# Reordered normalisation and transpose prologue, and a read-add-store path for the last two output blocks

A Trainium2 kernel in raw Bass for eight cores, reviewed for correctness before it was run.

## The reference

~~~python
import numpy as np
import jax
import jax.numpy as jnp
def _softmax(x, axis=-1):
    return jax.nn.softmax(x, axis=axis)
def _gelu(x):
    return jax.nn.gelu(x, approximate=True)
def _silu(x):
    return jax.nn.silu(x)
def _sigmoid(x):
    return jax.nn.sigmoid(x)
def _layernorm(x, axis=-1, eps=1e-5):
    m = jnp.mean(x, axis=axis, keepdims=True)
    v = jnp.var(x, axis=axis, keepdims=True)
    return (x - m) / jnp.sqrt(v + eps)
def _scatter_add(tgt, idx, src, axis=0):
    return tgt.at[idx].add(src)
def _segment_sum(src, seg, n):
    return jax.ops.segment_sum(src, seg, n)
kernel_name = 'mk_prb_d1_jaxref_2048_968005'
def setup_inputs(seed: int = 0):
    np.random.seed(seed)
    _w = jnp.asarray
    def _L0_attn_setup():
        import jax, jax.numpy as jnp
        import numpy as np
        HIDDEN = 2048
        INTER = 4096
        KCONV = 4096
        DT_RANK = 128
        SSM_N = 16
        B_SZ, SEQ = (2, 4096)
        key = jax.random.key(seed)
        ks = jax.random.split(key, 8)
        s = 0.02
        return {'hidden_states': jax.random.normal(ks[0], (B_SZ, SEQ, HIDDEN), jnp.float32), 'W_in': jax.random.normal(ks[1], (2 * INTER, HIDDEN), jnp.float32) * s, 'conv_w': jax.random.normal(ks[2], (INTER, KCONV), jnp.float32) * s, 'W_x': jax.random.normal(ks[3], (DT_RANK + 2 * SSM_N, INTER), jnp.float32) * s, 'W_dt': jax.random.normal(ks[4], (INTER, DT_RANK), jnp.float32) * s, 'b_dt': jax.random.normal(ks[5], (INTER,), jnp.float32) * s, 'D': jnp.ones((INTER,), jnp.float32), 'W_out': jax.random.normal(ks[6], (HIDDEN, INTER), jnp.float32) * s}
    _L0_attn_in = _L0_attn_setup()
    def _L0_ffn_setup():
        import jax, jax.numpy as jnp
        import numpy as np
        B, P = (32, 256)
        DIMS = [2048, 4096, 4096, 2048]
        key = jax.random.key(seed)
        ks = jax.random.split(key, 7)
        def lin(k, fan_out, fan_in):
            s = 1.0 / np.sqrt(fan_in)
            return jax.random.uniform(k, (fan_out, fan_in), jnp.float32, -s, s)
        return {'classifier_input': jax.random.normal(ks[0], (B, P, DIMS[0]), jnp.float32), 'W1': lin(ks[1], DIMS[1], DIMS[0]), 'b1': jax.random.uniform(ks[2], (DIMS[1],), jnp.float32, -0.02, 0.02), 'W2': lin(ks[3], DIMS[2], DIMS[1]), 'b2': jax.random.uniform(ks[4], (DIMS[2],), jnp.float32, -0.02, 0.02), 'W3': lin(ks[5], DIMS[3], DIMS[2]), 'b3': jax.random.uniform(ks[6], (DIMS[3],), jnp.float32, -0.02, 0.02)}
    _L0_ffn_in = _L0_ffn_setup()
    _d = {
        "L0_attn_hidden_states": _L0_attn_in["hidden_states"],
        "L0_attn_W_in": _L0_attn_in["W_in"],
        "L0_attn_conv_w": _L0_attn_in["conv_w"],
        "L0_attn_W_x": _L0_attn_in["W_x"],
        "L0_attn_W_dt": _L0_attn_in["W_dt"],
        "L0_attn_b_dt": _L0_attn_in["b_dt"],
        "L0_attn_D": _L0_attn_in["D"],
        "L0_attn_W_out": _L0_attn_in["W_out"],
        "L0_ffn_W1": _L0_ffn_in["W1"],
        "L0_ffn_b1": _L0_ffn_in["b1"],
        "L0_ffn_W2": _L0_ffn_in["W2"],
        "L0_ffn_b2": _L0_ffn_in["b2"],
        "L0_ffn_W3": _L0_ffn_in["W3"],
        "L0_ffn_b3": _L0_ffn_in["b3"],
    }
    _x0 = _d["L0_attn_hidden_states"]
    _d["L0_attn_hidden_states"] = jax.random.normal(jax.random.fold_in(jax.random.key(seed), 1), (1, 8192, 2048), dtype=_x0.dtype)
    del _x0
    return _d
def reference(L0_attn_hidden_states, L0_attn_W_in, L0_attn_conv_w, L0_attn_W_x, L0_attn_W_dt, L0_attn_b_dt, L0_attn_D, L0_attn_W_out, L0_ffn_W1, L0_ffn_b1, L0_ffn_W2, L0_ffn_b2, L0_ffn_W3, L0_ffn_b3):
    def _L0_attn_ref(hidden_states, W_in, conv_w, W_x, W_dt, b_dt, D, W_out):
        import jax, jax.numpy as jnp
        import numpy as np
        HIDDEN = 2048
        INTER = 4096
        KCONV = 4096
        DT_RANK = 128
        SSM_N = 16
        B_SZ, SEQ = (2, 4096)
        xz = jnp.einsum('bsh,ih->bsi', hidden_states, W_in)
        x, z = jnp.split(xz, 2, axis=-1)
        x = jnp.einsum('bsk,ik->bsi', x, conv_w)
        x_proj = jnp.einsum('bsi,pi->bsp', x, W_x)
        delta_raw = x_proj[..., :DT_RANK]
        B = x_proj[..., DT_RANK:DT_RANK + SSM_N]
        C = x_proj[..., DT_RANK + SSM_N:]
        delta = jax.nn.softplus(jnp.einsum('bsr,ir->bsi', delta_raw, W_dt))
        y = x * D
        z = jax.nn.silu(z)
        return jnp.einsum('bsi,hi->bsh', y * z, W_out)
    def _L0_ffn_ref(classifier_input, W1, b1, W2, b2, W3, b3):
        import jax, jax.numpy as jnp
        import numpy as np
        B, P = (32, 256)
        DIMS = [2048, 4096, 4096, 2048]
        x = classifier_input
        x = jax.nn.relu(jnp.einsum('bpd,hd->bph', x, W1) + b1)
        x = jax.nn.relu(jnp.einsum('bpd,hd->bph', x, W2) + b2)
        out = jnp.einsum('bpd,od->bpo', x, W3) + b3
        return out
    x = L0_attn_hidden_states
    xn = _layernorm(x, axis=-1)
    x = x + _L0_attn_ref(xn, L0_attn_W_in, L0_attn_conv_w, L0_attn_W_x, L0_attn_W_dt, L0_attn_b_dt, L0_attn_D, L0_attn_W_out) + _L0_ffn_ref(xn, L0_ffn_W1, L0_ffn_b1, L0_ffn_W2, L0_ffn_b2, L0_ffn_W3, L0_ffn_b3)
    return x
~~~

## The kernel before

This version passed the check below.

~~~python
import numpy as np
import ml_dtypes
from contextlib import ExitStack
import concourse.bass as bass
import concourse.mybir as mybir
from concourse.bass_utils import run_bass_kernel_spmd
F32 = mybir.dt.float32
F16 = mybir.dt.float16
BF16 = mybir.dt.bfloat16
AF = mybir.ActivationFunctionType
ALU = mybir.AluOpType
HID = 2048
INTER = 4096
SEQ = 8192
N_CORES = 8
TC = SEQ // N_CORES
NT = TC // 128
TH = 512
NPAIR = 16
NCH = 4
CW = 256
NRING = 7
BLK = {"11": 0, "22": 1, "12": 2, "21": 3}
FM = [
    dict(w="WX", nk=8, kind="copy", dst="X1S", src=None),
    dict(w="WZ", nk=8, kind="silu", dst="ZS", src=None),
    dict(w="W1", nk=8, kind="relu", bcol=0, dst="H1S", src=None),
    dict(w="WC", nk=16, kind="gate", dst="GS", src="X1S"),
    dict(w="W2", nk=16, kind="relu", bcol=32, dst="H2S", src="H1S"),
]
TM = [
    dict(w="WO", src="GS"),
    dict(w="W3", src="H2S"),
]
class Ctr:
    def __init__(self, name):
        self.name = name
        self.v = 0
        self.h = None
class Line:
    def __init__(self):
        self.ops = []
        self.met = {}
    def need(self, *toks):
        for t in toks:
            if t is None:
                continue
            c, v = t
            if self.met.get(c, 0) < v:
                self.met[c] = v
                self.ops.append(lambda e, c=c, v=v: e.wait_ge(c.h, v))
    def do(self, fn, c=None, n=1):
        if c is None:
            self.ops.append(fn)
            return None
        c.v += n
        self.ops.append(lambda e: fn(e).then_inc(c.h, n))
        return (c, c.v)
def build_program():
    nc = bass.Bass("TRN2", target_bir_lowering=False)
    dram = {}
    def din(name, shape, dt):
        dram[name] = nc.dram_tensor(name, shape, dt, kind="ExternalInput")
    din("X", [TC, HID], F32)
    for st in FM:
        din(st["w"], [128, NPAIR * 4 * st["nk"] * 128], F16)
    for st in TM:
        din(st["w"], [128, NCH * 4 * 16 * CW], F16)
    din("CONST", [128, 97], F32)
    din("IDH", [128, 128], BF16)
    din("BB3", [128, HID], F32)
    dram["OUT"] = nc.dram_tensor("OUT", [TC, HID], F32, kind="ExternalOutput")
    for name in ("X1S", "ZS", "H1S", "GS", "H2S"):
        dram[name] = nc.dram_tensor(name, [128, 4 * 16 * TH], BF16, kind="Internal")
    sp, pool, pe, dve, act = Line(), Line(), Line(), Line(), Line()
    ctrs = []
    def ctr(name):
        c = Ctr(name)
        ctrs.append(c)
        return c
    c_pe, c_act, c_dve, c_pool = ctr("pe"), ctr("act"), ctr("dve"), ctr("pool")
    c_wr = [ctr(f"wr{i}") for i in range(12)]
    c_wo = [ctr(f"wo{i}") for i in range(9)]
    c_xl = [ctr(f"xl{i}") for i in range(NT)]
    c_k = [ctr(f"k{i}") for i in range(2)]
    c_st = [ctr(f"st{i}") for i in range(3)]
    c_zl = [ctr(f"zl{i}") for i in range(3)]
    c_fl = [ctr(f"fl{i}") for i in range(7)]
    c_hl = [ctr(f"hl{i}") for i in range(4)]
    c_bx = [ctr(f"bx{i}") for i in range(2)]
    c_b3 = ctr("b3")
    c_rs = [ctr(f"rs{i}") for i in range(NRING)]
    with ExitStack() as ctx:
        def sb(name, cols, dt):
            return ctx.enter_context(nc.sbuf_tensor(name, [128, cols], dt))
        sF = sb("sF", 7 * 8192, BF16)
        sW = sb("sW", 9 * 4096, F16)
        sM = sb("sM", 5120, F32)
        sST = sb("sST", NT * 32, F32)
        sCN = sb("sCN", 97, F32)
        sID = sb("sID", 128, BF16)
        ps = [ctx.enter_context(nc.psum_tensor(f"ps{b}", [128, 512], F32)) for b in range(8)]
        for c in ctrs:
            c.h = ctx.enter_context(nc.semaphore(c.name))
        def f_at(slot, dt=BF16, lo=0, n=8192):
            ap = sF[:, slot * 8192 + lo:slot * 8192 + lo + n]
            return ap if dt == BF16 else ap.bitcast(dt)
        def f_f32(slot, half):
            return sF[:, slot * 8192 + half * 4096:slot * 8192 + (half + 1) * 4096].bitcast(F32)
        def e_buf(i):
            return sM[:, i * 512:(i + 1) * 512]
        def fbuf(i):
            return sM[:, 1024 + i * 512:1024 + (i + 1) * 512]
        def stg(i, q=None):
            ap = sM[:, 2048 + i * 1024:2048 + (i + 1) * 1024].bitcast(BF16)
            return ap if q is None else ap[:, q * 512:(q + 1) * 512]
        def ring(i):
            return sM[:, 1024 + i * 512:1024 + (i + 1) * 512]
        def b3_at(half):
            c0 = 1024 + NRING * 512 + half * CW
            return sM[:, c0:c0 + CW].unsqueeze(1).broadcast_to([128, 2, CW])
        def by_tiles(ap):
            return ap.rearrange("p (b i) -> p b i", b=2)
        tk_cn = act.do(lambda e: e.dma_start(sCN[:], dram["CONST"][:]), c_k[0], 16)
        tk_id = act.do(lambda e: e.dma_start(sID[:], dram["IDH"][:]), c_k[1], 16)
        def xt(j):
            if j < 6:
                return f_f32(4 + j // 2, j % 2)
            return sW[:, (j - 2) * 4096:(j - 1) * 4096].bitcast(F32)
        def xtm(j):
            return sM[:, (j % 4) * 1024:(j % 4 + 1) * 1024].bitcast(BF16)
        tk_x = {}
        tk_norm = {}
        def load_x(j):
            tk_x[j] = sp.do(lambda e: e.dma_start(xt(j), dram["X"][j * 128:(j + 1) * 128, :]),
                            c_xl[j], 16)
        pairs = [(si, p) for si in range(len(FM)) for p in range(NPAIR)]
        NG = len(pairs)
        gran = [None] * 18
        tk_wr = {}
        raw_at = {}
        def raw_base(g):
            nk = FM[pairs[g][0]]["nk"]
            return (g % 6) * 4096 if nk == 8 else ((g - 48) % 3) * 8192
        holder = [None] * 12
        next_w = [0]
        def load_ready(upto, ahead):
            while next_w[0] < min(NG, upto + 1 + ahead):
                g = next_w[0]
                n4 = 4 * FM[pairs[g][0]]["nk"] * 128
                places = range(raw_base(g) // 2048, (raw_base(g) + n4) // 2048)
                if any(holder[x] is not None and holder[x] > upto for x in places):
                    return
                load_w(g)
                for x in places:
                    holder[x] = g
                next_w[0] += 1
        def load_w(g):
            si, p = pairs[g]
            st = FM[si]
            nk = st["nk"]
            n = nk * 128
            base = raw_base(g)
            raw_at[g] = base
            g0, gn = base // 2048, 4 * n // 2048
            ci = 2 * (base // 4096)
            toks = [None, None]
            for a in ((1, 0) if g == 0 else (0, 1)):
                sp.need(*[gran[x] for x in range(g0 + a * gn // 2, g0 + (a + 1) * gn // 2)])
                c0 = (p * 4 + 2 * a) * n
                toks[a] = sp.do(
                    lambda e, a=a, c0=c0, base=base, n=n, w=st["w"]:
                    e.dma_start(sW[:, base + 2 * a * n:base + (2 * a + 2) * n],
                                dram[w][:, c0:c0 + 2 * n]),
                    c_wr[ci + a], 16)
            tk_wr[g] = toks
        def w_at(g, m):
            n = FM[pairs[g][0]]["nk"] * 128
            if m in (3, 7, 6, 4):
                c0 = raw_at[g] + {3: 0, 7: 1, 6: 2, 4: 3}[m] * n
            else:
                c0 = 24576 + (g % 2) * 6144 + {5: 0, 2: 1, 1: 2}[m] * 2048
            return c0, n
        tk_w = {}
        def w_op(line, c, out, a, b, sub):
            return line.do(lambda e: e.tensor_tensor(out, a, b, ALU.subtract if sub else ALU.add), c)
        def w_sum(g, m):
            c0, n = w_at(g, m)
            raw = [sW[:, raw_at[g] + i * n:raw_at[g] + (i + 1) * n] for i in range(4)]
            out = sW[:, c0:c0 + n]
            a, b, sub = {5: (0, 1, False), 2: (2, 3, False), 1: (0, 3, False),
                         6: (2, 0, True), 7: (1, 3, True)}[m]
            dve.need(tk_wr[g][0] if m == 5 else None, tk_wr[g][1] if m != 5 else None)
            if m in (5, 2, 1):
                dve.need(gran[c0 // 2048])
            else:
                dve.need(tk_w[(g, {6: 2, 7: 5}[m])], tk_w[(g, 1)])
            tk_w[(g, m)] = w_op(dve, c_dve, out, raw[a], raw[b], sub)
        form = {}
        form_tok = {}
        rawblk = {}
        def f_sum(si, m, out, a, b, sub, dt, nchunk, n, toks):
            got = []
            w = n // nchunk
            for i in range(nchunk):
                dve.need(*toks)
                o, x, y = (v[:, i * w:(i + 1) * w] for v in (out, a, b))
                got.append(w_op(dve, c_dve, o, x, y, sub))
            form[(si, m)] = out
            form_tok[(si, m)] = got
        tk_pe = {}
        def product(key, si, m, bank, g, extra):
            st = FM[si]
            nk = st["nk"]
            c0, _ = w_at(g, m)
            rhs = form[(si, m)]
            ftok = form_tok[(si, m)]
            per = nk // len(ftok)
            if m in (3, 4):
                pe.need(tk_wr[g][0 if m == 3 else 1])
            else:
                pe.need(tk_w[(g, m)])
            pe.need(*extra)
            first = m in (5, 2, 1)
            for k in range(nk):
                if k % per == 0:
                    pe.need(ftok[k // per])
                last = k == nk - 1
                def mm(e, k=k, st0=(first and k == 0), last=last):
                    return e.matmul(ps[bank][:], sW[:, c0 + k * 128:c0 + (k + 1) * 128],
                                    rhs[:, k * TH:(k + 1) * TH], start=st0, stop=last,
                                    skip_group_check=True)
                tk = pe.do(mm, c_pe if last else None)
            tk_pe[key] = tk
        for j in range(NT):
            load_x(j)
        load_ready(-1, 4)
        tk_rstd, tk_evac, bank_tok = {}, {}, {}
        EVB = [4, 5, 6, 7]
        evac_of = {}
        ev_n = [0]
        def stats_dve(j):
            sbase = j * 32
            dve.need(tk_x[j])
            for q in range(4):
                t = dve.do(lambda e, q=q: e.bn_stats(sST[:, sbase + q * 6:sbase + q * 6 + 6],
                                                     xt(j)[:, q * 512:(q + 1) * 512]), c_dve)
            dve.need(t)
            return dve.do(lambda e: e.bn_aggr(sST[:, sbase + 24:sbase + 26],
                                              sST[:, sbase:sbase + 24]), c_dve)
        def rstd_act(j, tok):
            sbase = j * 32
            act.need(tok, tk_cn)
            t = act.do(lambda e: e.activation(sST[:, sbase + 26:sbase + 27], sST[:, sbase + 25:sbase + 26],
                                              AF.Ln, bias=sCN[:, 96:97], scale=1.0), c_act)
            act.need(t)
            tk_rstd[j] = act.do(lambda e: e.activation(sST[:, sbase + 27:sbase + 28],
                                                       sST[:, sbase + 26:sbase + 27],
                                                       AF.Exp, bias=0.0, scale=-0.5), c_act)
        def norm(j, line, c):
            sbase = j * 32
            line.need(tk_rstd[j], tk_x[j])
            if j >= 4:
                line.need(tk_tr[j - 4])
            tk_norm[j] = line.do(lambda e: e.tensor_scalar(
                xtm(j), xt(j), sST[:, sbase + 24:sbase + 25], sST[:, sbase + 27:sbase + 28],
                ALU.subtract, ALU.mult), c)
        def negmean_dve(j):
            sbase = j * 32
            dve.need(tok_a[j])
            tk_neg[j] = dve.do(lambda e: e.tensor_scalar(
                sST[:, sbase + 29:sbase + 30], sST[:, sbase + 24:sbase + 25], -1.0, None, ALU.mult), c_dve)
        def nmr_act(j):
            sbase = j * 32
            act.need(tk_rstd[j], tk_neg[j])
            tk_nmr[j] = act.do(lambda e: e.activation(
                sST[:, sbase + 28:sbase + 29], sST[:, sbase + 29:sbase + 30], AF.Copy, bias=0.0,
                scale=sST[:, sbase + 27:sbase + 28]), c_act)
        def norm_act(j):
            sbase = j * 32
            act.need(tk_nmr[j], tk_x[j])
            if j >= 4:
                act.need(tk_tr[j - 4])
            tk_norm[j] = act.do(lambda e: e.activation(
                xtm(j), xt(j), AF.Identity, bias=sST[:, sbase + 28:sbase + 29],
                scale=sST[:, sbase + 27:sbase + 28]), c_act)
        tok_a = {}
        tk_nmr = {}
        tk_neg = {}
        tk_tr = {}
        tr_tok = {}
        def transposes(j):
            pe.need(tk_norm[j], tk_id)
            for q in ((0, 1) if j < 4 else (1, 0)):
                b = EVB[ev_n[0] % 4]
                pe.need(bank_tok.get(b))
                view = ps[b][:].bitcast(BF16)
                for kk in range(8):
                    k = q * 8 + kk
                    tok = pe.do(lambda e, k=k, kk=kk, view=view: e.transpose(
                        view[:, kk * 128:(kk + 1) * 128],
                        xtm(j)[:, k * 128:(k + 1) * 128], sID[:]), c_pe if kk == 7 else None)
                tr_tok[(j, q)] = (b, tok)
                ev_n[0] += 1
            tk_tr[j] = tok
        XN = {"22": (0, 0), "11": (0, 4096), "12": (2, 0), "21": (2, 4096)}
        def evac_tr(j, q, line):
            b, tok = tr_tok[(j, q)]
            blk = f"{q + 1}{j // 4 + 1}"
            s, lo = XN[blk]
            dst = f_at(s, F16, lo, 4096).rearrange("p (k t) -> p k t", k=8)[:, :, (j % 4) * 128:(j % 4 + 1) * 128]
            src = ps[b][:].bitcast(BF16).rearrange("p (k t) -> p k t", k=8)
            if line is dve:
                dve.need(tok)
                t = dve.do(lambda e: e.tensor_copy(dst, src), c_dve)
            else:
                act.need(tok)
                t = act.do(lambda e: e.activation(dst, src, AF.Copy, bias=0.0, scale=1.0), c_act)
            bank_tok[b] = evac_of[(j, q)] = t
            tk_evac.setdefault(blk, []).append(t)
        xn = {b: f_at(s, F16, lo, 4096) for b, (s, lo) in XN.items()}
        OUT1, OUT3, OUT4 = f_at(3, F16, 0, 4096), f_at(1, F16, 0, 4096), f_at(1, F16, 4096, 4096)
        def by_tile(ap, t):
            return ap.rearrange("p (k t) -> p k t", k=8)[:, :, t * 128:(t + 1) * 128]
        def tile_form(m, t):
            out, a, b, sub = {1: (OUT1, "11", "22", False), 3: (OUT3, "12", "22", True)}[m]
            dve.need(evac_of[(t, 0)] if m == 1 else evac_of[(t + 4, 0)], evac_of[(t + 4, 1)])
            tok = w_op(dve, c_dve, by_tile(out, t), by_tile(xn[a], t), by_tile(xn[b], t), sub)
            form[(0, m)], form_tok[(0, m)] = out, [tok]
        def S(j):
            tok_a[j] = stats_dve(j)
        def N(j):
            norm(j, dve, c_dve)
        def N_act(j):
            nmr_act(j)
            norm_act(j)
        def R(j):
            rstd_act(j, tok_a[j])
        def E(j, q, line=act):
            evac_tr(j, q, line)
        S(0)
        R(0)
        S(1)
        R(1)
        N(0)
        transposes(0)
        S(2)
        negmean_dve(2)
        N(1)
        transposes(1)
        E(0, 0)
        E(0, 1)
        R(2)
        N_act(2)
        transposes(2)
        S(3)
        R(3)
        E(1, 0)
        E(1, 1)
        S(4)
        negmean_dve(4)
        N(3)
        transposes(3)
        R(4)
        N_act(4)
        S(5)
        E(2, 0)
        E(2, 1)
        transposes(4)
        R(5)
        E(3, 0)
        E(3, 1)
        S(6)
        N(5)
        transposes(5)
        R(6)
        E(4, 1)
        E(4, 0)
        S(7)
        N(6)
        E(5, 1)
        R(7)
        E(5, 0, dve)
        transposes(6)
        w_sum(0, 2)
        for si in range(3):
            form[(si, 2)], form_tok[(si, 2)] = xn["11"], [tk_evac["11"][-1]]
        product((0, 2), 0, 2, 1, 0, [])
        N(7)
        transposes(7)
        E(6, 1)
        E(7, 1)
        gran[8] = gran[9] = tk_norm[6]
        gran[10] = gran[11] = tk_norm[7]
        load_ready(-1, 5)
        w_sum(0, 5)
        w_sum(1, 2)
        E(6, 0, dve)
        w_sum(1, 5)
        for si in range(3):
            form[(si, 5)], form_tok[(si, 5)] = xn["22"], [tk_evac["22"][-1]]
        E(7, 0, dve)
        for t in range(4):
            tile_form(1, t)
        w_sum(0, 1)
        product((0, 5), 0, 5, 0, 0, [])
        product((1, 2), 0, 2, 4, 1, [bank_tok[4]])
        product((1, 5), 0, 5, 3, 1, [])
        for t in range(4):
            tile_form(3, t)
        def early_forms():
            f_sum(0, 4, OUT4, xn["21"], xn["11"], True, F16, 2, 4096, [tk_evac["21"][-1], tk_evac["11"][-1]])
        def late_forms():
            f_sum(0, 6, xn["12"], xn["12"], xn["11"], False, F16, 2, 4096,
                  [form_tok[(0, 3)][-1], tk_evac["12"][-1]])
            f_sum(0, 7, xn["21"], xn["21"], xn["22"], False, F16, 2, 4096, [form_tok[(0, 4)][-1]])
            for si in (1, 2):
                for m in (1, 3, 4, 6, 7):
                    form[(si, m)], form_tok[(si, m)] = form[(0, m)], form_tok[(0, m)]
        tk_xc = {}
        def x_copy(j):
            rows = slice(j * 128, (j + 1) * 128)
            tk_xc[j] = act.do(lambda e: e.dma_start(dram["OUT"][rows, :], dram["X"][rows, :]), c_bx[j % 2], 16)
        tk_s2, tk_d, tk_e, tk_c22, tk_c11 = {}, {}, {}, {}, {}
        tk_o = {}
        tk_store = {}
        tk_z = {}
        stored = {}
        bank_a, bank_b, bank_c = {}, {}, {}
        def banks(g):
            s = g % 2
            return 3 * s, 3 * s + 1, 3 * s + 2
        def snap_b(g):
            _, b, _ = banks(g)
            act.need(tk_pe[(g, 2)], tk_c11.get(g - 2), tk_o.get((g - 2, "11")), tk_c22.get(g - 2))
            tk_s2[g] = act.do(lambda e: e.activation(e_buf(g % 2), ps[b][:], AF.Copy, bias=0.0, scale=1.0), c_act)
        def make_d(g):
            a, _, _ = banks(g)
            dve.need(tk_s2[g], tk_pe[(g, 5)])
            tk_d[g] = dve.do(lambda e: e.tensor_tensor(e_buf(g % 2), ps[a][:], e_buf(g % 2), ALU.add), c_dve)
        def make_e(g):
            _, _, c = banks(g)
            dve.need(tk_d[g], tk_pe[(g, 1)])
            tk_e[g] = dve.do(lambda e: e.tensor_tensor(e_buf(g % 2), ps[c][:], e_buf(g % 2), ALU.subtract), c_dve)
        def bias_of(st, p, half):
            col = st["bcol"] + half * 16 + p
            return sCN[:, col:col + 1]
        def d_of(p, half):
            return sCN[:, 64 + half * 16 + p:65 + half * 16 + p]
        def free_stage(line, g):
            line.need(tk_store.get(g - 3))
        def emit_final(g, blk, src, tok):
            si, p = pairs[g]
            st = FM[si]
            half = int(blk[0]) - 1
            dst = stg(g % 3, BLK[blk])
            kind = st["kind"]
            if kind == "gate":
                dve.need(tok, tk_z[g])
                tk_o[(g, blk)] = dve.do(lambda e: e.scalar_tensor_tensor(
                    dst, src, d_of(p, half), dst, ALU.mult, ALU.mult), c_dve)
                return
            act.need(tok)
            free_stage(act, g)
            if kind == "copy":
                fn = lambda e: e.activation(dst, src, AF.Copy, bias=0.0, scale=1.0)
            elif kind == "silu":
                fn = lambda e: e.activation(dst, src, AF.Silu, bias=0.0, scale=1.0)
            else:
                fn = lambda e: e.activation(dst, src, AF.Relu, bias=bias_of(st, p, half), scale=1.0)
            tk_o[(g, blk)] = act.do(fn, c_act)
        def close(g, m):
            a, b, _ = banks(g)
            si, p = pairs[g]
            direct = FM[si]["kind"] == "copy"
            blk = "22" if m == 6 else "11"
            bank = a if m == 6 else b
            dve.need(tk_pe[(g, m)], tk_e[g])
            if direct:
                free_stage(dve, g)
                out = stg(g % 3, BLK[blk])
            elif m == 6:
                dve.need(tk_o.get((g - 2, "22")))
                out = fbuf(g % 2)
            else:
                out = e_buf(g % 2)
            t = dve.do(lambda e: e.tensor_tensor(out, ps[bank][:], e_buf(g % 2), ALU.add), c_dve)
            (tk_c22 if m == 6 else tk_c11)[g] = t
            if direct:
                tk_o[(g, blk)] = t
            else:
                emit_final(g, blk, out, t)
        def store_pair(g):
            si, p = pairs[g]
            d = dram[FM[si]["dst"]][:, :].rearrange("p (b k t) -> p b k t", b=4, k=16)[:, :, p, :]
            pool.need(*[tk_o[(g, b)] for b in BLK])
            tk_store[g] = pool.do(
                lambda e: e.dma_start(d, stg(g % 3).rearrange("p (b t) -> p b t", b=4)), c_st[g % 3], 16)
            stored[FM[si]["dst"]] = [tk_store[x] for x in range(max(0, g - 2), g + 1)]
        def load_z(g):
            si, p = pairs[g]
            s = dram["ZS"][:, :].rearrange("p (b k t) -> p b k t", b=4, k=16)[:, :, p, :]
            pool.need(tk_store.get(g - 3), *stored["ZS"])
            tk_z[g] = pool.do(
                lambda e: e.dma_start(stg(g % 3).rearrange("p (b t) -> p b t", b=4), s), c_zl[g % 3], 16)
        SLOT = {3: {5: 4, 2: 5, 1: 0, 6: 6, 7: 3, 3: 1, 4: 2}}
        def follow(cur):
            return {5: cur[5], 2: cur[2], 1: cur[1], 6: cur[3], 7: cur[4], 3: cur[6], 4: cur[7]}
        for s in (4, 5, 6):
            SLOT[s] = follow(SLOT[s - 1])
        SRC = {3: "X1S", 4: "H1S", 5: "GS", 6: "H2S"}
        LAND = {"22": 5, "11": 2, "12": 6, "21": 7}
        tk_raw = {}
        def load_blk(s, blk, toks, q=pool):
            slot = SLOT[s][LAND[blk]]
            c = c_fl[slot] if q is pool else c_hl[BLK[blk]]
            q.need(*toks)
            q.need(*stored[SRC[s]])
            o = BLK[blk] * 8192
            tk_raw[(s, blk)] = q.do(lambda e: e.dma_start(f_at(slot), dram[SRC[s]][:, o:o + 8192]),
                                       c, 16)
        def new_forms(s, m, toks=()):
            def at(x):
                return f_at(SLOT[s][LAND[x]])
            if m in (5, 2):
                blk = {5: "22", 2: "11"}[m]
                form[(s, m)], form_tok[(s, m)] = at(blk), [tk_raw[(s, blk)]]
                return
            a, b, sub = {1: ("11", "22", False), 3: ("12", "22", True), 4: ("21", "11", True),
                         6: ("12", "11", False), 7: ("21", "22", False)}[m]
            need = [tk_raw[(s, a)], tk_raw[(s, b)], *toks]
            if m == 6:
                need.append(form_tok[(s, 3)][-1])
            if m == 7:
                need.append(form_tok[(s, 4)][-1])
            f_sum(s, m, f_at(SLOT[s][m]), at(a), at(b), sub, BF16, 4, 8192, need)
        def phase_a(g, between=None):
            si, _ = pairs[g]
            a, b, c = banks(g)
            if g > 1:
                product((g, 5), si, 5, a, g, [tk_c22.get(g - 2)])
                product((g, 2), si, 2, b, g, [tk_c11.get(g - 2), tk_s2.get(g - 2)])
            if between is not None:
                phase_c(between)
            product((g, 1), si, 1, c, g, [tk_e.get(g - 2)])
            n = FM[si]["nk"] * 128
            for m in (5, 2, 1):
                gran[w_at(g, m)[0] // 2048] = tk_pe[(g, m)]
        def phase_b(g):
            si, _ = pairs[g]
            a, b, _ = banks(g)
            product((g, 3), si, 3, a, g, [tk_d[g]])
            product((g, 4), si, 4, b, g, [tk_s2[g]])
        def phase_c(g):
            si, _ = pairs[g]
            a, b, _ = banks(g)
            product((g, 6), si, 6, a, g, [tk_o[(g, "12")]])
            product((g, 7), si, 7, b, g, [tk_o[(g, "21")]])
            n4 = 4 * FM[si]["nk"] * 128
            for x in range(raw_at[g] // 2048, (raw_at[g] + n4) // 2048):
                gran[x] = tk_pe[(g, 7)]
        def is_last(g):
            return g + 1 == NG or pairs[g + 1][0] != pairs[g][0]
        out_first = {}
        for g in range(NG):
            si, p = pairs[g]
            st = FM[si]
            kind = st["kind"]
            s_next = si + 1
            first = p == 0 and si >= 3
            if first:
                phase_a(g, between=g - 1)
                snap_b(g)
                if si == 3:
                    new_forms(si, 3, [tk_pe[(g - 1, 4)]])
                w_sum(g + 1, 5)
                w_sum(g + 1, 2)
                make_d(g)
                close(g - 1, 6)
                if si != 3:
                    new_forms(si, 3, [tk_pe[(g - 1, 6)]])
                close(g - 1, 7)
                new_forms(si, 4, [tk_pe[(g - 1, 7)]])
                make_e(g)
                w_sum(g + 1, 1)
                w_sum(g, 6)
                w_sum(g, 7)
                new_forms(si, 6)
            else:
                if g == 1:
                    pe.need(*[bank_tok[x] for x in EVB])
                phase_a(g)
                if g > 0:
                    phase_c(g - 1)
                snap_b(g)
                if 0 < g < NG - 1:
                    w_sum(g + 1, 5)
                    w_sum(g + 1, 2)
                make_d(g)
                if g == 0:
                    early_forms()
                if g + 1 < NG:
                    w_sum(g + 1, 1)
                make_e(g)
                w_sum(g, 6)
                w_sum(g, 7)
                if g == 0:
                    late_forms()
                if g > 0:
                    close(g - 1, 6)
                    close(g - 1, 7)
            phase_b(g)
            a, b, _ = banks(g)
            emit_final(g, "12", ps[a][:], tk_pe[(g, 3)])
            emit_final(g, "21", ps[b][:], tk_pe[(g, 4)])
            if first:
                new_forms(si, 7)
            load_ready(g - 1, 6)
            last = is_last(g)
            tail = last and si >= 2
            if tail and si >= 3:
                load_blk(s_next, "22", [tk_pe[(g, 5)]])
                load_blk(s_next, "11", [tk_pe[(g, 2)]])
            if tail and si == 2:
                load_blk(s_next, "21", [tk_pe[(g, 1)]])
            if g > 0:
                store_pair(g - 1)
            if tail and si >= 3:
                load_blk(s_next, "12", [tk_pe[(g, 3)]])
                load_blk(s_next, "21", [tk_pe[(g, 4)]])
            if si == 2 and p == 8:
                bg = [tk_norm[j] for j in range(6)]
                load_blk(3, "22", bg)
                load_blk(3, "11", bg)
                load_blk(3, "12", bg)
            if si == 4 and p % 2 == 0 and p < 16:
                x_copy(p // 2)
            if g + 1 < NG and FM[pairs[g + 1][0]]["kind"] == "gate":
                load_z(g + 1)
            if tail:
                new_forms(s_next, 5)
                new_forms(s_next, 2)
                if g + 1 < NG:
                    new_forms(s_next, 1, [tk_pe[(g, 1)]] if si >= 3 else [tk_pe[(g, 5)], tk_pe[(g, 2)]])
        L = NG - 1
        def slot_toks(i):
            return [gran[2 * i], gran[2 * i + 1]]
        base_of = {g: raw_at[g] // 4096 for g in (L - 2, L - 1, L)}
        order = [base_of[L - 2], base_of[L - 2] + 1, base_of[L - 1], base_of[L - 1] + 1, 6, 7, 8]
        late = [base_of[L], base_of[L] + 1]
        wslot = {}
        wtok = {}
        wfree = {}
        def o_at(i):
            return sW[:, i * 4096:(i + 1) * 4096]
        def o_load(si, c, key, slot):
            a, b = int(key[0]) - 1, int(key[1]) - 1
            c0 = ((c * 2 + a) * 2 + b) * 4096
            sp.need(*wfree[slot])
            wslot[(si, c, key)] = slot
            wtok[(si, c, key)] = sp.do(
                lambda e: e.dma_start(o_at(slot), dram[TM[si]["w"]][:, c0:c0 + 4096]), c_wo[slot], 16)
        def o_sum(si, c, m, slot=None):
            x, y, sub = {5: ("11", "12", False), 2: ("21", "22", False), 1: ("11", "22", False),
                         6: ("21", "11", True), 7: ("12", "22", True)}[m]
            ax, ay = o_at(wslot[(si, c, x)]), o_at(wslot[(si, c, y)])
            toks = [wtok[(si, c, x)], wtok[(si, c, y)]]
            if slot is None:
                slot = wslot[(si, c, x)]
                toks += [wtok[(si, c, {6: 2, 7: 5}[m])][-1], wtok[(si, c, 1)][-1]]
            else:
                toks += wfree[slot]
            out = o_at(slot)
            wslot[(si, c, m)] = slot
            got = []
            for i in range(2):
                dve.need(*toks)
                got.append(w_op(dve, c_dve, out[:, i * 2048:(i + 1) * 2048], ax[:, i * 2048:(i + 1) * 2048],
                                ay[:, i * 2048:(i + 1) * 2048], sub))
            wtok[(si, c, m)] = got
        a_l, b_l, c_l = banks(L)
        a_k, b_k, c_k = banks(L - 1)
        OB = {"A": [6, 7], "B": [a_k, b_k], "C": [c_k, c_l]}
        ob_tok = {6: [], 7: [], a_k: [tk_c22[L - 1]], b_k: [tk_c11[L - 1]], c_k: [tk_e[L - 1]], c_l: [tk_e[L]]}
        e_start = []
        def o_product(si, c, m, extra):
            s = 5 + si
            bs = OB[{5: "A", 3: "A", 6: "A", 2: "B", 4: "B", 7: "B", 1: "C"}[m]]
            key = {3: "11", 4: "22"}.get(m, m)
            w = o_at(wslot[(si, c, key)])
            wt = wtok[(si, c, key)]
            wts = wt if isinstance(wt, list) else [wt]
            lhs = form[(s, m)]
            ftok = form_tok[(s, m)]
            per = 16 // len(ftok)
            wper = 16 // len(wts)
            for u in range(2):
                pe.need(*extra(u))
                for tp in (2 * u, 2 * u + 1):
                    lo = (tp % 2) * CW
                    for k in range(16):
                        if tp == 0 and k % per == 0:
                            pe.need(ftok[k // per])
                        if tp == 0 and k % wper == 0:
                            pe.need(wts[k // wper])
                        last = k == 15
                        start = m in (5, 2, 1) and k == 0 and tp % 2 == 0
                        def mm(e, tp=tp, k=k, start=start, last=last, bank=bs[u], lo=lo):
                            return e.matmul(ps[bank][:, lo:lo + CW],
                                            lhs[:, k * TH + tp * 128:k * TH + (tp + 1) * 128],
                                            w[:, k * CW:(k + 1) * CW], start=start, stop=last,
                                            skip_group_check=True)
                        t = pe.do(mm, c_pe if last and tp % 2 == 1 else None)
                tk_pe[("o", si, c, m, u)] = t
            wfree[wslot[(si, c, key)]] = [t]
        ot = {}
        items = [(si, c, m, u) for si in range(2) for c in range(NCH) for m in (3, 4, 6, 7) for u in range(2)]
        tk_ro, tk_rst = {}, {}
        def place(name, si, c, m, u):
            ih, th = {3: (0, 1), 4: (1, 0), 6: (1, 1), 7: (0, 0)}[m]
            r0 = th * 512 + u * 256
            c0 = ih * 1024 + c * CW
            return dram[name][r0:r0 + 256, c0:c0 + CW].rearrange("(b p) i -> p b i", b=2)
        def r_store(n):
            si, c, m, u = items[n]
            i = n % NRING
            pool.need(tk_ro[n], tk_rst.get(n - 32))
            if n == 0:
                pool.need(tk_xc[6], tk_xc[7])
            dst = place("OUT", si, c, m, u)
            tk_rst[n] = pool.do(lambda e: e.dma_start(dst, ring(i).rearrange("p (b i) -> p b i", b=2),
                                                      accum_op=ALU.add), c_rs[i], 16)
        def o_snap(si, c, u):
            act.need(tk_pe[("o", si, c, 2, u)], ot.get(("c11", u)))
            if (si, c) == (0, 0):
                act.need(*e_start)
            ot[("s2", u)] = act.do(lambda e: e.activation(e_buf(u), ps[OB["B"][u]][:], AF.Copy,
                                                          bias=0.0, scale=1.0), c_act)
        def o_d(si, c, u):
            dve.need(ot[("s2", u)], tk_pe[("o", si, c, 5, u)])
            ot[("d", u)] = dve.do(lambda e: e.tensor_tensor(e_buf(u), ps[OB["A"][u]][:], e_buf(u), ALU.add), c_dve)
        def o_e(si, c, u):
            dve.need(ot[("d", u)], tk_pe[("o", si, c, 1, u)])
            ot[("e", u)] = dve.do(lambda e: e.tensor_tensor(e_buf(u), ps[OB["C"][u]][:], e_buf(u),
                                                            ALU.subtract), c_dve)
        def ring_free(line, n):
            if n < NRING:
                line.need(*e_start, *[tk_store[x] for x in (L, L - 1, L - 2)])
            else:
                line.need(tk_rst[n - NRING])
        b3_used = []
        tk_b3 = {}
        def b3_load(c):
            sp.need(*(b3_used[-1:] or [*e_start, *[tk_store[x] for x in (L, L - 1, L - 2)]]))
            c0 = 1024 + NRING * 512
            src = dram["BB3"][:, :].rearrange("p (h n i) -> p h n i", h=2, n=NCH)[:, :, c, :]
            tk_b3[c] = sp.do(lambda e: e.dma_start(sM[:, c0:c0 + 2 * CW].rearrange("p (h i) -> p h i", h=2), src),
                             c_b3, 16)
        def o_close(n):
            si, c, m, u = items[n]
            r = ring(n % NRING)
            bank = ps[OB["A" if m in (3, 6) else "B"][u]][:]
            tok = tk_pe[("o", si, c, m, u)]
            half = {3: 0, 4: 1, 6: 1, 7: 0}[m]
            if m in (3, 4) and si == 0:
                act.need(tok)
                ring_free(act, n)
                tk_ro[n] = act.do(lambda e: e.activation(r, bank, AF.Copy, bias=0.0, scale=1.0), c_act)
                return
            if m in (3, 4):
                dve.need(tok, tk_b3[c])
                ring_free(dve, n)
                tk_ro[n] = dve.do(lambda e: e.tensor_tensor(by_tiles(r), by_tiles(bank), b3_at(half), ALU.add), c_dve)
                return
            base, bt = e_buf(u), ot[("e", u)]
            if si == 1:
                if m == 6:
                    ring_free(dve, n)
                base = r if m == 6 else e_buf(u)
                dve.need(ot[("e", u)], tk_b3[c], ot.get(("c22", u)) if m == 7 else None)
                bt = dve.do(lambda e: e.tensor_tensor(by_tiles(base), by_tiles(e_buf(u)), b3_at(half), ALU.add), c_dve)
                b3_used.append(bt)
            dve.need(tok, bt)
            ring_free(dve, n)
            tk_ro[n] = dve.do(lambda e: e.tensor_tensor(r, bank, base, ALU.add), c_dve)
            ot[({6: "c22", 7: "c11"}[m], u)] = tk_ro[n]
        for i in range(9):
            wfree[i] = [t for t in slot_toks(i) if t is not None]
        def o_prepare(si, c, slots, then=lambda key: None):
            for key, s in zip(("11", "12", "21", "22"), slots[:4]):
                o_load(si, c, key, s)
                then(key)
            return slots[4:7]
        chunks = [(si, c) for si in range(2) for c in range(NCH)]
        sum_slots = {}
        def refresh(slots):
            for s in slots:
                wfree[s] = [t for t in slot_toks(s) if t is not None]
        refresh(order)
        sum_slots[0] = o_prepare(0, 0, order)
        o_sum(0, 0, 5, sum_slots[0][0])
        new_forms(5, 1, [tk_pe[(L, 1)]])
        o_sum(0, 0, 2, sum_slots[0][1])
        o_sum(0, 0, 1, sum_slots[0][2])
        def finish_pairs():
            phase_c(L)
            close(L, 6)
            new_forms(5, 3, [tk_pe[(L, 6)]])
            close(L, 7)
            store_pair(L)
            refresh(late)
            e_start.extend(t for g in (L - 1, L) for t in (tk_c22[g], tk_c11[g], tk_o[(g, "22")], tk_o[(g, "11")]))
        def phase_oa(x):
            si, c = chunks[x]
            def free_of(which, key):
                return lambda u: ob_tok[OB[which][u]] if x == 0 else [ot[(key, u)]]
            o_product(si, c, 5, free_of("A", "c22"))
            o_product(si, c, 2, free_of("B", "c11"))
            if x == 0:
                finish_pairs()
            o_product(si, c, 1, free_of("C", "e"))
        def close_items(x, which):
            for i in which:
                o_close(8 * x + i)
                r_store(8 * x + i)
        for x, (si, c) in enumerate(chunks):
            s = 5 + si
            n0 = 8 * x
            phase_oa(x)
            if si == 1:
                b3_load(c)
            for u in range(2):
                o_snap(si, c, u)
                o_d(si, c, u)
            if x == 0:
                new_forms(5, 4, [tk_pe[(L, 7)]])
            for u in range(2):
                o_e(si, c, u)
            if c == 0:
                new_forms(s, 6)
            o_sum(si, c, 6)
            o_product(si, c, 3, lambda u: [ot[("d", u)]])
            o_product(si, c, 4, lambda u: [ot[("s2", u)]])
            nxt = x + 1 < len(chunks)
            switch = c == NCH - 1 and si == 0
            if nxt:
                mine = [wslot[(si, c, k)] for k in (5, 2, 1, "11", "22")]
                if x == 0:
                    spare = late
                slots = spare + mine
                after = {}
                if switch:
                    after = {"12": ("22", 5), "21": ("11", 2)}
                sum_slots[x + 1] = o_prepare(*chunks[x + 1], slots, lambda key: [
                    load_blk(6, blk, [tk_pe[("o", si, c, m, 1)]], sp) for blk, m in [after[key]]] if key in after else None)
                if switch:
                    load_blk(6, "12", [tk_pe[("o", si, c, 3, 1)]], sp)
                    load_blk(6, "21", [tk_pe[("o", si, c, 4, 1)]], sp)
            if c == 0:
                close_items(x, (0, 1))
                o_sum(si, c, 7)
                new_forms(s, 7)
                close_items(x, (2, 3))
            else:
                o_sum(si, c, 7)
                close_items(x, (0, 1, 2, 3))
            if switch:
                new_forms(6, 5)
                new_forms(6, 2)
                new_forms(6, 1, [tk_pe[("o", si, c, 1, 1)]])
            if nxt:
                o_sum(*chunks[x + 1], 5, sum_slots[x + 1][0])
            o_product(si, c, 6, lambda u: [tk_ro[n0 + u]])
            o_product(si, c, 7, lambda u: [tk_ro[n0 + 2 + u]])
            spare = [wslot[(si, c, 6)], wslot[(si, c, 7)]]
            close_items(x, (4, 5))
            if nxt:
                o_sum(*chunks[x + 1], 2, sum_slots[x + 1][1])
            close_items(x, (6, 7))
            if switch:
                new_forms(6, 3, [tk_pe[("o", si, c, 6, 1)]])
            if nxt:
                o_sum(*chunks[x + 1], 1, sum_slots[x + 1][2])
            if switch:
                new_forms(6, 4, [tk_pe[("o", si, c, 7, 1)]])
        for n in range(len(items) - NRING, len(items)):
            pool.need(tk_rst[n])
        block = ctx.enter_context(nc.Block())
        @block.sync
        def _(e):
            for fn in sp.ops:
                fn(e)
        @block.gpsimd
        def _(e):
            for fn in pool.ops:
                fn(e)
        @block.tensor
        def _(e):
            for fn in pe.ops:
                fn(e)
        @block.vector
        def _(e):
            for fn in dve.ops:
                fn(e)
        @block.scalar
        def _(e):
            for fn in act.ops:
                fn(e)
    return nc
def _stage_pairs(W, nk):
    return np.ascontiguousarray(
        W.reshape(2, 16, 128, 2, nk, 128).transpose(5, 1, 0, 3, 4, 2).reshape(128, 16 * 4 * nk * 128)
    ).astype(np.float16)
def _stage_chunks(W):
    return np.ascontiguousarray(
        W.reshape(2, NCH, CW, 2, 16, 128).transpose(5, 1, 0, 3, 4, 2).reshape(128, NCH * 4 * 16 * CW)
    ).astype(np.float16)
def kernel(**inputs):
    X = np.asarray(inputs["L0_attn_hidden_states"], np.float32).reshape(SEQ, HID)
    W_in = np.asarray(inputs["L0_attn_W_in"], np.float32)
    conv_w = np.asarray(inputs["L0_attn_conv_w"], np.float32)
    W_out = np.asarray(inputs["L0_attn_W_out"], np.float32)
    D = np.asarray(inputs["L0_attn_D"], np.float32)
    W1 = np.asarray(inputs["L0_ffn_W1"], np.float32)
    b1 = np.asarray(inputs["L0_ffn_b1"], np.float32)
    W2 = np.asarray(inputs["L0_ffn_W2"], np.float32)
    b2 = np.asarray(inputs["L0_ffn_b2"], np.float32)
    W3 = np.asarray(inputs["L0_ffn_W3"], np.float32)
    b3 = np.asarray(inputs["L0_ffn_b3"], np.float32)
    _unused = (inputs["L0_attn_W_x"], inputs["L0_attn_W_dt"],
               inputs["L0_attn_b_dt"])
    del _unused
    consts = np.zeros((128, 97), np.float32)
    consts[:, 96] = 1e-5
    consts[:, 0:32] = b1.reshape(32, 128).T
    consts[:, 32:64] = b2.reshape(32, 128).T
    consts[:, 64:96] = D.reshape(32, 128).T
    shared = {
        "WX": _stage_pairs(W_in[:INTER], 8), "WZ": _stage_pairs(W_in[INTER:], 8),
        "W1": _stage_pairs(W1, 8), "WC": _stage_pairs(conv_w, 16), "W2": _stage_pairs(W2, 16),
        "WO": _stage_chunks(W_out), "W3": _stage_chunks(W3),
        "CONST": consts, "IDH": np.eye(128, dtype=np.float32).astype(ml_dtypes.bfloat16),
        "BB3": np.ascontiguousarray(np.broadcast_to(b3, (128, HID))),
    }
    nc = build_program()
    in_maps = []
    for c in range(N_CORES):
        in_maps.append({"X": np.ascontiguousarray(X[c * TC:(c + 1) * TC]), **shared})
    res = run_bass_kernel_spmd(nc, in_maps, core_ids=list(range(N_CORES)))
    out = np.concatenate([np.asarray(r["OUT"]) for r in res.results], axis=0)
    return out.reshape(1, SEQ, HID).astype(np.float32)
~~~

## The change

The change shortens the two ends of the kernel. At the start, row tile 6 is normalised on ScalarE and tile 7 in two column halves on VectorE, so that TensorE can transpose the second half early; the first product moves behind all the transposes. At the end, the last two output blocks no longer go through an accumulating DMA. Their current OUT values are loaded into the ring ahead of time, added on VectorE, and written back by a plain store from the sync queue.

~~~diff
--- before.py
+++ after.py
@@ -88,8 +88,10 @@
     c_fl = [ctr(f"fl{i}") for i in range(7)]
     c_hl = [ctr(f"hl{i}") for i in range(4)]
     c_bx = [ctr(f"bx{i}") for i in range(2)]
     c_b3 = ctr("b3")
+    c_res = [ctr(f"res{i}") for i in range(2)]
+    c_end = [ctr(f"end{i}") for i in range(2)]
     c_rs = [ctr(f"rs{i}") for i in range(NRING)]
     with ExitStack() as ctx:
         def sb(name, cols, dt):
             return ctx.enter_context(nc.sbuf_tensor(name, [128, cols], dt))
@@ -264,8 +266,17 @@
                 line.need(tk_tr[j - 4])
             tk_norm[j] = line.do(lambda e: e.tensor_scalar(
                 xtm(j), xt(j), sST[:, sbase + 24:sbase + 25], sST[:, sbase + 27:sbase + 28],
                 ALU.subtract, ALU.mult), c)
+        def norm_halves(j):
+            sbase = j * 32
+            for q in (1, 0):
+                dve.need(tk_rstd[j], tk_x[j], tk_tr[j - 4])
+                tk_norm[j] = dve.do(lambda e, q=q: e.tensor_scalar(
+                    xtm(j)[:, q * 1024:(q + 1) * 1024], xt(j)[:, q * 1024:(q + 1) * 1024],
+                    sST[:, sbase + 24:sbase + 25], sST[:, sbase + 27:sbase + 28],
+                    ALU.subtract, ALU.mult), c_dve)
+                tk_half[(j, q)] = tk_norm[j]
         def negmean_dve(j):
             sbase = j * 32
             dve.need(tok_a[j])
             tk_neg[j] = dve.do(lambda e: e.tensor_scalar(
@@ -286,13 +297,15 @@
                 scale=sST[:, sbase + 27:sbase + 28]), c_act)
         tok_a = {}
         tk_nmr = {}
         tk_neg = {}
+        tk_half = {}
         tk_tr = {}
         tr_tok = {}
         def transposes(j):
-            pe.need(tk_norm[j], tk_id)
+            pe.need(tk_id)
             for q in ((0, 1) if j < 4 else (1, 0)):
+                pe.need(tk_half.get((j, q), tk_norm[j]))
                 b = EVB[ev_n[0] % 4]
                 pe.need(bank_tok.get(b))
                 view = ps[b][:].bitcast(BF16)
                 for kk in range(8):
@@ -370,40 +383,40 @@
         R(5)
         E(3, 0)
         E(3, 1)
         S(6)
+        negmean_dve(6)
         N(5)
         transposes(5)
         R(6)
+        N_act(6)
+        S(7)
         E(4, 1)
+        R(7)
         E(4, 0)
-        S(7)
-        N(6)
+        transposes(6)
         E(5, 1)
-        R(7)
+        w_sum(0, 2)
         E(5, 0, dve)
-        transposes(6)
-        w_sum(0, 2)
-        for si in range(3):
-            form[(si, 2)], form_tok[(si, 2)] = xn["11"], [tk_evac["11"][-1]]
-        product((0, 2), 0, 2, 1, 0, [])
-        N(7)
+        norm_halves(7)
         transposes(7)
         E(6, 1)
         E(7, 1)
         gran[8] = gran[9] = tk_norm[6]
         gran[10] = gran[11] = tk_norm[7]
         load_ready(-1, 5)
         w_sum(0, 5)
+        E(6, 0, dve)
+        for si in range(3):
+            form[(si, 2)], form_tok[(si, 2)] = xn["11"], [tk_evac["11"][-1]]
+            form[(si, 5)], form_tok[(si, 5)] = xn["22"], [tk_evac["22"][-1]]
         w_sum(1, 2)
-        E(6, 0, dve)
         w_sum(1, 5)
-        for si in range(3):
-            form[(si, 5)], form_tok[(si, 5)] = xn["22"], [tk_evac["22"][-1]]
         E(7, 0, dve)
         for t in range(4):
             tile_form(1, t)
         w_sum(0, 1)
+        product((0, 2), 0, 2, 1, 0, [])
         product((0, 5), 0, 5, 0, 0, [])
         product((1, 2), 0, 2, 4, 1, [bank_tok[4]])
         product((1, 5), 0, 5, 3, 1, [])
         for t in range(4):
@@ -720,11 +733,24 @@
             ih, th = {3: (0, 1), 4: (1, 0), 6: (1, 1), 7: (0, 0)}[m]
             r0 = th * 512 + u * 256
             c0 = ih * 1024 + c * CW
             return dram[name][r0:r0 + 256, c0:c0 + CW].rearrange("(b p) i -> p b i", b=2)
+        def is_end(n):
+            return n >= len(items) - 2
+        tk_res = {}
+        def res_load(n):
+            si, c, m, u = items[n]
+            sp.need(tk_rst[n - 32], tk_rst[n - NRING])
+            src = place("OUT", si, c, m, u)
+            tk_res[n] = sp.do(lambda e: e.dma_start(by_tiles(ring(n % NRING)), src), c_res[u], 16)
         def r_store(n):
             si, c, m, u = items[n]
             i = n % NRING
+            if is_end(n):
+                sp.need(tk_ro[n])
+                dst = place("OUT", si, c, m, u)
+                tk_rst[n] = sp.do(lambda e: e.dma_start(dst, by_tiles(ring(i))), c_end[u], 16)
+                return
             pool.need(tk_ro[n], tk_rst.get(n - 32))
             if n == 0:
                 pool.need(tk_xc[6], tk_xc[7])
             dst = place("OUT", si, c, m, u)
@@ -777,10 +803,14 @@
                 if m == 6:
                     ring_free(dve, n)
                 base = r if m == 6 else e_buf(u)
                 dve.need(ot[("e", u)], tk_b3[c], ot.get(("c22", u)) if m == 7 else None)
-                bt = dve.do(lambda e: e.tensor_tensor(by_tiles(base), by_tiles(e_buf(u)), b3_at(half), ALU.add), c_dve)
+                bt = dve.do(lambda e, base=base: e.tensor_tensor(by_tiles(base), by_tiles(e_buf(u)), b3_at(half), ALU.add), c_dve)
                 b3_used.append(bt)
+                if is_end(n):
+                    dve.need(bt, tk_res[n])
+                    bt = dve.do(lambda e: e.tensor_tensor(r, r, e_buf(u), ALU.add), c_dve)
+                    base = r
             dve.need(tok, bt)
             ring_free(dve, n)
             tk_ro[n] = dve.do(lambda e: e.tensor_tensor(r, bank, base, ALU.add), c_dve)
             ot[({6: "c22", 7: "c11"}[m], u)] = tk_ro[n]
@@ -820,8 +850,10 @@
                 finish_pairs()
             o_product(si, c, 1, free_of("C", "e"))
         def close_items(x, which):
             for i in which:
+                if is_end(8 * x + i):
+                    res_load(8 * x + i)
                 o_close(8 * x + i)
                 r_store(8 * x + i)
         for x, (si, c) in enumerate(chunks):
             s = 5 + si
@@ -883,9 +915,9 @@
                 o_sum(*chunks[x + 1], 1, sum_slots[x + 1][2])
             if switch:
                 new_forms(6, 4, [tk_pe[("o", si, c, 7, 1)]])
         for n in range(len(items) - NRING, len(items)):
-            pool.need(tk_rst[n])
+            (sp if is_end(n) else pool).need(tk_rst[n])
         block = ctx.enter_context(nc.Block())
         @block.sync
         def _(e):
             for fn in sp.ops:
~~~

## The check

The check is the build for the chip, then a run in the instruction-level simulator with its race detector on. The run must end, and the outputs must be finite and agree with the reference within bounds. The ways it can end:

A. it passes
B. a data race: two accesses to the same memory (SBUF, PSUM or DRAM) that nothing orders, a PSUM bank conflict among them
C. a semaphore race: a wait that different increments can meet, or an increment or clear that is not ordered with a wait and can change what the wait sees
D. deadlock or hang: instructions wait on each other for ever, whether the build finds the cycle, the simulator stops, or the run times out
E. NaN or inf turns up in an output or on the way
F. wrong values: finite, but they differ from the reference by more than the check allows
G. a read of memory that was never written or still holds another tile's data, or an access out of bounds
H. the build refuses the kernel: no space, an operand or instruction that the hardware rules do not allow, or a check of the builder such as low-precision accumulation
I. the chip stops the program with an error

## The review, before the run

**Prologue: who may run when.**
- `N_act(6)` has its inputs. `negmean_dve(6)` follows `S(6)`, and `nmr_act` waits on `tk_rstd[6], tk_neg[6]`.
- Its target `xtm(6)` is slot 2, last read by `transposes(2)`. `norm_act` waits on `tk_tr[2]`.
- `norm_halves(7)` waits on `tk_rstd[7]`, `tk_x[7]` and `tk_tr[3]`, the last reader of slot 3.
- In `transposes(7)`, q=1 reads k = 8..15, which is columns 1024..2047. That is exactly the half behind `tk_half[(7, 1)]`. Tiles without halves fall back to `tk_norm[j]`.

**PSUM banks 4 to 7.**
- They rotate in call order. Tile 6 takes 4 and 5; tile 7 takes 6 and 7.
- `E(4,1)` and `E(4,0)` are recorded before `transposes(6)`. `E(5,1)` and `E(5,0,dve)` are recorded before `transposes(7)`. So `bank_tok.get(b)` returns the newest evacuation each time.
- `product((1, 2), …)` into bank 4 still carries `bank_tok[4]`, set by `E(6,1)`. Bank 5 is covered by the `g == 1` wait.

**Cycles.**
- ScalarE order is R6, N6, E(4,1), R7, E(4,0), E(5,1), E(6,1), E(7,1).
- VectorE order is S6, neg6, N5, S7, w_sum(0,2), E(5,0), the halves of tile 7, then the rest.
- R7 needs S7, which sits behind N5; N5 needs only R5 and `tk_tr[1]`. E(5,0) needs tile 5's transposes, which need N5 and E(3,*). The halves need R7. No wait points forward.

**Reuse of raw tiles.**
- `xt(6)` and `xt(7)` cover granules 8..11. `gran[8] = gran[9] = tk_norm[6]` is now a ScalarE token, and the bn statistics precede it through R6.
- `tk_norm[7]` is the second half's token. VectorE completes in order, so it covers both halves.
- The staging and `e_buf` areas that overlay `xtm` are written only after products queued behind every transpose.

**Forms.** `tk_evac["11"][-1]` is E(3,0) and `tk_evac["22"][-1]` is E(7,1). Both are recorded before the forms are set, and the moved product still uses the same bank and weights.

**Last two blocks.**
- `is_end` picks n = 62 and 63 of 64, both `(1, 3, 7, u)`.
- `res_load(62)` waits for `tk_rst[30]`, the previous write of that OUT block, and `tk_rst[55]`, the last reader of ring 6 (62 % 7 = 55 % 7 = 6). For 63 these are 31 and 56, ring 0.
- The copy of X into OUT precedes item 0 through `tk_xc[6], tk_xc[7]`, so the bytes read are initialised.
- Each `c_res` and `c_end` counter carries one DMA of 16. Each `c_rs` counter never has two DMAs in flight, because `ring_free` gates reuse. The total is 66 semaphores.
- Sync order is load 62, wait `tk_ro[62]`, store 62, load 63, wait `tk_ro[63]`, store 63. `tk_ro[62]` does not need load 63, so nothing locks; load 63 is merely late.
- VectorE adds b3 into `e_buf`, waits `bt, tk_res[n]`, forms `r + e_buf`, waits `bt`, then adds the bank. The total is OUT + bank + e + b3, the same as accumulation.
- Rebinding `base = r` would have corrupted the earlier deferred lambda, but `base=base` now pins it. The final lambda should see `r`, and does.
- Shapes are `[128, 2, 256]` fp32 on both sides.
- The final waits cover 57..61 on the pool queue and 62, 63 on sync. Items 55 and 56 are already waited for.

**Least trusted.** Sync-queue reads and writes of OUT overlap in time with pool accumulations such as item 58. Item 58 shares rows 0..255 with item 62, but its columns are 1792..2047 against 768..1023. The bytes are disjoint, so only a coarse interval test would object. The DMA engines page of the Trainium skill restricts accumulations beside accesses of the same bytes, which this is not.

Chances: A 89%, B 4%, C 1%, D 2%, E 0.5%, F 2%, G 0.5%, H 0.8%, I 0.2%.
Forecast: A

## The result

The version passed the check. It also gave the right result on a Trainium2 chip.

## An earlier try

An earlier version of this change failed with a data race:

~~~text
PsumBankConflict: PSUM bank conflict (core 0): PE WRITE(ps4) and the earlier Activation READ(ps4) both use PSUM bank 4, partitions 0-31, and nothing orders them: the earlier instruction is Activation instruction #31 and engine PE is only synchronized with Activation instructions through #30. Two engines may not access one 2048-byte PSUM bank within the same 32-partition quadrant at the same time, reads included and whether or not their bytes overlap (here partitions 0-127 on Activation and 0-127 on PE): the bank is one single-ported RAM per partition and the hardware does not arbitrate. On trn2 the NEFF runs to completion and NRT reports TRAINIUM_NC_ERROR_TYPE_PSUM_COLLISION (NRT_EXEC_COMPLETED_WITH_ERR, code 1004), a colliding read can return corrupted data and a colliding Activation or DVE write is mostly dropped; measured for every pairing of a PE write, an Activation read or write and a DVE read or write in one block, clean across quadrants and across banks. Order the two with a semaphore wait, or put them on different banks. (neuron-cc's scheduler fences such pairs, in a pass concourse does not run; Tile serializes the accesses to each PSUM bank.)
[cut]
~~~

From that version to this one:

~~~diff
--- before.py
+++ after.py
@@ -390,10 +390,10 @@
         R(6)
         N_act(6)
         S(7)
-        transposes(6)
         E(4, 1)
         R(7)
         E(4, 0)
+        transposes(6)
         E(5, 1)
         w_sum(0, 2)
         E(5, 0, dve)
@@ -804,7 +804,7 @@
                     ring_free(dve, n)
                 base = r if m == 6 else e_buf(u)
                 dve.need(ot[("e", u)], tk_b3[c], ot.get(("c22", u)) if m == 7 else None)
-                bt = dve.do(lambda e: e.tensor_tensor(by_tiles(base), by_tiles(e_buf(u)), b3_at(half), ALU.add), c_dve)
+                bt = dve.do(lambda e, base=base: e.tensor_tensor(by_tiles(base), by_tiles(e_buf(u)), b3_at(half), ALU.add), c_dve)
                 b3_used.append(bt)
                 if is_end(n):
                     dve.need(bt, tk_res[n])
~~~

## Why

**The bank rotation in the prologue.** `b = EVB[ev_n[0] % 4]` advances twice per tile. Tiles 0, 2, 4 and 6 therefore take banks 4 and 5, and tiles 1, 3, 5 and 7 take banks 6 and 7. From tile 4 on, q=1 comes first, so `transposes(6)` writes bank 4 and then bank 5, which last held tile 4.

What orders the reuse is `pe.need(bank_tok.get(b))`. That lookup happens while the Python code is recording instructions. It returns whatever evacuation was recorded last, not the one that ought to come last.

In this version `E(4, 1)`, `R(7)` and `E(4, 0)` are recorded before `transposes(6)`. The lookups give E(4,1) for bank 4 and E(4,0) for bank 5. For tile 7, `E(5, 1)` and `E(5, 0, dve)` are recorded before `transposes(7)` in the same way.

**What the earlier try shows.** There `transposes(6)` stood one line after `S(7)`, before both evacuations of tile 4. `bank_tok[4]` still held E(2,0), which was already met, so no wait tied the PE write to E(4,1).

The message fits a count of the ScalarE line. R0 to R6 give 14 activations, `N_act` of 2, 4 and 6 gives 6, and the evacuations of tiles 0 to 3 give 8, which makes 28. With the two opening DMAs, the `norm_act` of tile 6 is the 30th and E(4,1) the 31st.

PE was "only synchronized with Activation instructions through #30" because it waited for `tk_norm[6]`; #31 is E(4,1), reading `ps4`. The numbering rule is inferred from this fit. Bank 5 stood open in the same way against E(4,0), but the report names only bank 4.

**The deferred `base`.** `Line.do` stores lambdas that run inside the block, long after `o_close` has returned. For items 62 and 63 `o_close` later sets `base = r`. The default argument in `lambda e, base=base:` keeps the bias add writing to `e_buf(u)`.

The earlier try lacked it. By reading, the first add would then write `r`, unordered against the load of OUT. If the load landed before that add, the block would end as bank + 2e + b3, with the old OUT lost; if it landed after it, b3 would be lost instead. This is not run: that try stopped at the bank conflict, and both repairs came together.

**The read-add-store path.** Items 62 and 63 use rings 6 and 0, and `sp.need(tk_rst[n - 32], tk_rst[n - NRING])` waits for stores 55 and 56, the last readers of those rings. Without that second token the load could overwrite a ring still being filled or drained (not run).

`dve.need(bt, tk_res[n])` orders the load before `r + e_buf(u)`, and `sp.need(tk_ro[n])` orders the sum before the plain store. Only items n − 32 and n accumulate or store into those OUT bytes after the copy of X, so no third writer can fall between load and store.

**The halves of tile 7.** q=1 reads columns 1024 to 2047 and waits for `tk_half[(7, 1)]`, the half that `for q in (1, 0)` computes first. Raw-weight reuse waits for the later token, and its count on `c_dve` includes the first half's increment.

**Not settled.** No run isolates the `base=base` repair, any single wait of the tail path, or the gain in time.

## On a chip

The chip run is stated and gave the right result, so the values are confirmed there, but nothing shown gives its timing or how often it was repeated. The PSUM page of the Trainium skill says the hardware does not arbitrate bank accesses and that near the edge of the overlap a read can be wrong without an error, so the ordering rests on the waits in the code and the race detector rather than on one good chip run.

## The review in hindsight

The forecast was right. The deciding step was that "`E(4,1)` and `E(4,0)` are recorded before `transposes(6)`", so that `bank_tok.get(b)` "returns the newest evacuation each time". This is the order whose reversal made the earlier try fail. The review worked out the bank numbers and treated the lookup as depending on record order.

It also saw the second repair: "Rebinding `base = r` would have corrupted the earlier deferred lambda, but `base=base` now pins it."

The ranking can be questioned, though nothing in this version failed. The review called the sync-queue traffic on OUT the place of least trust, although the same paragraph finds those bytes disjoint. The earlier try shows that the prologue was fragile as well: there, moving one call by a few lines removes a wait. The claim about staging and `e_buf` overlaying `xtm` is correct but was given without a quoted line.

## What to carry to other kernels

Where a wait comes from a table filled while instructions are recorded, moving a call can change which token it finds. After every reorder, list for each reused PSUM bank the reader that must be finished and check that its token is recorded before the lookup. A wait on another instruction of the same engine orders nothing that the engine issues after that instruction, as the conflict between #30 and #31 shows.
